# A change to a kernel

A Trainium2 kernel in Tile. Each change is traced through the code before it is run; then its result is given, and at the end why.

## The inputs

From the reference program:

~~~python
kernel_name = 'mk_conv_attn_hybrid_d4_conv_nhwc96_6cbbf9'
~~~

The reference program's inputs, by name, type and shape:

~~~text
x: float32 [4, 64, 64, 96]
L0_conv_W_in: float32 [384, 96]
L0_conv_conv_w: float32 [192, 192, 3, 3]
L0_conv_conv_b: float32 [192]
L0_conv_x_proj_w: float32 [38, 192]
L0_conv_dt_proj_w: float32 [192, 6]
L0_conv_dt_proj_b: float32 [192]
L0_conv_A_logs: float32 [192, 16]
L0_conv_Ds: float32 [192]
L0_conv_W_out: float32 [96, 192]
L1_conv_dw_kernel: float32 [3, 3, 1, 96]
L1_conv_dw_bias: float32 [96]
L1_conv_pw_kernel: float32 [1, 1, 96, 96]
L1_conv_pw_bias: float32 [96]
L1_conv_gamma: float32 [96]
L1_conv_beta: float32 [96]
L1_conv_moving_mean: float32 [96]
L1_conv_moving_var: float32 [96]
L2_attn_Wqkv: float32 [96, 288]
L2_attn_bqkv: float32 [288]
L2_attn_Wff: float32 [96, 96]
L2_attn_bff: float32 [96]
L2_ffn_W1: float32 [384, 96]
L2_ffn_b1: float32 [384]
L2_ffn_W2: float32 [96, 384]
L2_ffn_b2: float32 [96]
L3_attn_w1: float32 [192, 96]
L3_attn_bn1_gamma: float32 [192]
L3_attn_bn1_beta: float32 [192]
L3_attn_bn1_mean: float32 [192]
L3_attn_bn1_var: float32 [192]
L3_attn_r: float32 [192, 192]
L3_attn_i: float32 [192, 192]
L3_attn_rb: float32 [192]
L3_attn_ib: float32 [192]
L3_attn_w2: float32 [96, 192]
L3_attn_bn2_gamma: float32 [96]
L3_attn_bn2_beta: float32 [96]
L3_attn_bn2_mean: float32 [96]
L3_attn_bn2_var: float32 [96]
L3_ffn_W1: float32 [384, 96]
L3_ffn_b1: float32 [384]
L3_ffn_W2: float32 [96, 384]
L3_ffn_b2: float32 [96]
~~~

## The kernel

This version passes the check below. Parts that the changes do not touch are left out, as marked.

~~~python
from contextlib import ExitStack
from itertools import chain
import numpy as np
import concourse.bass as bass
import concourse.tile as tile
from concourse import mybir
from concourse._compat import with_exitstack
F32 = mybir.dt.float32
F16 = mybir.dt.float16
F8 = mybir.dt.float8e5
AF = mybir.ActivationFunctionType
ALU = mybir.AluOpType
PSUM = bass.MemoryType.PSUM
DRAM = bass.MemoryType.DRAM
NB = 4
HW = 64
L = HW * HW
C = 96
DI = 192
NS = 16
NG = DI // 8
RK = 6
BLK = 512
NBLK = L // BLK
# ... lines 25 to 29 left out
def tap_window(ky, kx, r0):
    dy, dx = ky - 1, kx - 1
    ra, rb = max(0, -dy - r0), min(RPB, HW - dy - r0)
    ca, cb = max(0, -dx), min(HW, HW - dx)
    return dy, dx, ra, rb, ca, cb
CH = 1024
NCH = L // CH
NEXT = "next"
LONG = "long"
class Region:
    def __init__(self, tc):
        self.tc, self.stack = tc, ExitStack()
    def sbuf(self, name):
        return self.stack.enter_context(self.tc.tile_pool(name=name, bufs=1, reuse_waits="tile"))
    def psum(self, name):
        return self.stack.enter_context(
            self.tc.tile_pool(name=name, bufs=1, space=PSUM, reuse_waits="tile")
        )
    def close(self):
        self.stack.close()
@with_exitstack
def layers(ctx: ExitStack, tc: tile.TileContext, a: dict, out):
    nc = tc.nc
    ca = ctx.enter_context(tc.tile_pool(name="a_const", bufs=1))
    cb = ctx.enter_context(tc.tile_pool(name="b_const", bufs=1))
    dr = ctx.enter_context(tc.tile_pool(name="dram", bufs=1, space=DRAM))
    ordered = [False]
    def const(name, shape, src, pool=None):
# ... lines 58 to 69 stand in the diff
    d4 = const("d4", [C, 2], a["ds"])
    nega = const("nega", [128, NG], a["a_logs"])
    nc.vector.tensor_scalar(d4, d4, 4.0, None, ALU.mult)
    nc.scalar.activation(nega, nega, AF.Exp)
    nc.vector.tensor_scalar(nega, nega, -1.0, None, ALU.mult)
    num = ca.tile([128, 4], F32, tag="num", name="num")
    for k, v in enumerate((1.0, -1.0, 1e-5, 1.5)):
        nc.vector.memset(num[:, k : k + 1], v)
    def dram(name, shape):
        return [dr.tile(shape, F32, tag=f"{name}{b}", name=f"{name}{b}") for b in range(NB)]
    delta_s = [dram("delta_s", [DI, L]), dram("deltaT_s", [DI, L])]
    du_s = [dram("du_s", [DI, L]), dram("duT_s", [DI, L])]
    bc_s = [dram("bc_s", [2 * NS, L]), dram("bcT_s", [2 * NS, L])]
    y_s = [dram("y_s", [DI, L]), dram("yT_s", [DI, L])]
    y2_s = dram("y2_s", [DI, L])
    ud_s = dram("ud_s", [DI, L])
    sz_s = dram("sz_s", [DI, L])
    x1 = dram("x1", [C, L])
    z_s = dram("z_s", [128, 3, N1 * N1])
    def natural_exp():
        ins = nc.scalar.preload_act_table_set("natural_log_exp_and_others")
        if not ordered[0]:
            tc.keep_in_program_order(ins)
    late = []
    def store(dst, src):
        late.append((dst, src))
    def flush():
        for dst, src in late:
# ... lines 98 to 149 stand in the diff
    us, xps, xbs, szs = {}, {}, {}, {}
    def bank_taker(pool, n):
        free = list(range(n))
        def take(name, rows=C, cols=BLK, held=()):
            while not free:
                yield NEXT
                if held:
                    yield from settle(held)
            k = free.pop(0)
            t = pool.tile([128, BLK], F32, tag=f"bank{k}", name=name)
            return t[:rows, :cols], lambda: free.append(k)
        return take
    def settle(held):
        while held:
            cost, f, args = held.pop()
            yield cost
            f(*args)
# ... lines 167 to 175 stand in the diff
        def project():
            stats = wk.tile([C, NBLK, 6], F32, tag="stats", name="stats")
            held = []
            for i in range(NBLK + 2):
                if i >= 2:
                    yield (0, 0, 0, 0.7)
                    nc.vector.bn_stats(stats[:, i - 2, :], held[i - 2])
                else:
# ... lines 184 to 190 stand in the diff
            gn = wk.tile([C, 4], F32, tag="gn", name="gn", bufs=2)
            pm, give = yield from take("pm", C, 1)
            nc.tensor.matmul(pm, lhsT=gavg, rhs=mv[:, 0:1], start=True, stop=True)
            yield NEXT
            yield (0.5, 0.3, 1, 0)
            nc.scalar.copy(gn[:, 2:3], pm)
            give()
            nc.gpsimd.tensor_tensor(gn[:, 3:4], mv[:, 0:1], gn[:, 2:3], ALU.subtract)
            nc.gpsimd.tensor_tensor(gn[:, 3:4], gn[:, 3:4], gn[:, 3:4], ALU.mult)
            nc.gpsimd.tensor_tensor(gn[:, 3:4], gn[:, 3:4], mv[:, 1:2], ALU.add)
            pv, give = yield from take("pv", C, 1)
            nc.tensor.matmul(pv, lhsT=gavg, rhs=gn[:, 3:4], start=True, stop=True)
            yield NEXT
            yield (0, 0, 0, 0.2)
            nc.vector.tensor_scalar(gn[:, 3:4], pv, 1e-5, None, ALU.add)
            give()
            yield NEXT
            yield LONG
            nc.scalar.activation(gn[:, 3:4], gn[:, 3:4], AF.Sqrt)
            natural_exp()
            yield NEXT
            yield (0, 0, 1, 0.2)
            nc.vector.reciprocal(gn[:, 0:1], gn[:, 3:4])
            nc.gpsimd.tensor_tensor(gn[:, 1:2], gn[:, 2:3], gn[:, 0:1], ALU.mult)
            nc.gpsimd.tensor_scalar(gn[:, 1:2], gn[:, 1:2], -1.0, None, ALU.mult)
            def load_x(i):
                _, lo, hi = rows_of(i)
                xb = wk.tile([C, RPB + 2, HW], F32, tag="xb", name="xb", bufs=2)
                nc.sync.dma_start(
                    xb[:, : hi - lo, :],
                    x[:, lo * HW : hi * HW].rearrange("p (r w) -> p r w", w=HW),
                )
                return xb
            nxt = load_x(0)
            for i in range(NBLK):
                yield from until(lambda: i - 2 < count("conv") and i - 2 < count("z"))
# ... lines 227 to 230 left out
                xb = xbs[b, i] = nxt
                nc.scalar.activation(
                    xb[:, :n, :], xb[:, :n, :], AF.Identity, scale=gn[:, 0:1], bias=gn[:, 1:2]
                )
                xp = xps[b, i] = wk.tile([C, 2, RPB + 2, HW], F32, tag="xp", name="xp", bufs=2)
                for c in range(2):
                    for ra, rb in ((0, 5), (5, n)):
                        p, give = yield from take("p_xp", C, (rb - ra) * HW)
                        yield (0.8, 0, 0, 0)
                        nc.tensor.matmul(
                            p, lhsT=w_in[:, c * C : (c + 1) * C], rhs=xb[:, ra:rb, :],
# ... lines 242 to 245 left out
                        nc.scalar.copy(xp[:, c, ra:rb, :], p.rearrange("p (r w) -> p r w", w=HW))
                        give()
                done["project", b] = i + 1
                if i + 1 < NBLK:
                    yield from until(lambda: i - 1 < count("z"))
                    yield (0, 0, 0, 0, 1)
# ... lines 252 to 262 stand in the diff
                    nc.tensor.matmul(
                        p, lhsT=w_in[:, DI + c * C : DI + (c + 1) * C],
                        rhs=xb[:, r0 - lo : r0 - lo + RPB, :], start=True, stop=True,
# ... lines 266 to 268 left out
                    nc.scalar.copy(sz[:, c, :], p)
                    give()
                done["z", b] = i + 1
        def convolve():
            for i in range(NBLK):
                yield from until(lambda: i < count("project"))
                r0, lo, hi = rows_of(i)
                xp = xps.pop((b, i))
                for oc in range(2):
                    p, give = yield from take("p_conv")
                    pr = p.rearrange("p (r w) -> p r w", w=HW)
                    todo = [(t, kc) for t in conv_taps() for kc in range(2)]
                    for k, ((ky, kx), kc) in enumerate(todo):
# ... lines 282 to 284 left out
                        at = r0 + dy - lo
                        nc.tensor.matmul(
                            pr[:, ra:rb, ca_:cb_],
                            lhsT=conv_w[:, kc, ky * 3 + kx, oc * C : (oc + 1) * C],
                            rhs=xp[:, kc, at + ra : at + rb, ca_ + dx : cb_ + dx],
# ... lines 290 to 297 stand in the diff
                    yield (0, 0.68, 0, 0)
                    nc.scalar.activation(
                        u[:, oc, :], p, AF.Identity, bias=conv_b[:, oc : oc + 1]
                    )
                    give()
                done["u", b] = i + 1
        def k2(name, rows=C):
            return wk.tile([rows, BLK], F32, tag=name, name=name, bufs=2 * deep)
        soft = []
        def gates():
            for i in range(NBLK):
                yield from until(lambda: i < count("u") and i < count("z"))
                cols = slice(i * BLK, (i + 1) * BLK)
                u = us[b, i]
                sz = szs.pop((b, i))
                yield LONG
                flush()
# ... lines 315 to 322 left out
                for c in range(2):
                    ud = k2("ud")
# ... lines 325 to 357 left out
        def scan_inputs():
            for k in range(2 * NBLK):
# ... lines 360 to 362 left out
                e, r, w, lg, u = soft.pop(0)
                yield (0, 0, 1.25, 0)
                flush()
                done["back", b] = k // 2
                nc.gpsimd.tensor_tensor(w, w, e, ALU.subtract)
                yield (0, 0, 1.25, 0)
                nc.gpsimd.tensor_tensor(r, r, lg, ALU.add)
                yield (0, 0, 1.25, 0)
                nc.gpsimd.tensor_tensor(r, r, w, ALU.subtract)
                store(delta_s[0][b][rows, cols], r)
                yield (0, 0, 1.25, 0, 1.6)
                flush()
                nc.gpsimd.tensor_tensor(u, r, u, ALU.mult)
                store(du_s[0][b][rows, cols], u)
                done["soft" + str(c), b] = i + 1
            yield NEXT
            flush()
# ... lines 380 to 394 stand in the diff
            nxt.append(load_terms(k))
        yield NEXT
        yield NEXT
        sums = {}
        used = set()
        def gate(k, p, give, sz):
            nc.vector.tensor_tensor(sz, p, sz, ALU.mult)
            give()
            sums[k] = sz
        def add_up():
            held = []
# ... lines 406 to 412 stand in the diff
                for j, x in enumerate(nxt.pop(0)):
                    nc.tensor.matmul(p, lhsT=ident[:C, :C], rhs=x, start=(j == 0), stop=(j == 2))
                yield from settle(held)
                held.append(((0, 0, 0, 0.7), gate, (k, p, give, sz)))
                yield NEXT
                if k + 1 + ahead < 2 * NBLK:
                    yield (0, 0, 0, 0, 2.4)
                    nxt.append(load_terms(k + 1 + ahead))
            yield from settle(held)
        yield ("beside", add_up())
# ... lines 423 to 430 stand in the diff
                if c == 0:
                    p, give = yield from take("p_out")
                yield (0.9, 0, 0, 0)
                y = sums.pop(2 * i + c)
                nc.tensor.matmul(p, lhsT=w_out[:, c, :], rhs=y, start=(c == 0), stop=(c == 1))
                used.add(2 * i + c)
            yield NEXT
            yield (0, 0, 0, 0.7)
            nc.vector.tensor_tensor(xr, p, xr, ALU.add)
            give()
            yield NEXT
# ... lines 442 to 454 stand in the diff
    setup = ExitStack()
    tmp = setup.enter_context(tc.tile_pool(name="b_setup", bufs=4))
    tps = setup.enter_context(tc.tile_pool(name="b_setup_psum", bufs=1, space=PSUM))
    def scratch(name, shape):
        return tmp.tile(shape, F32, tag="w_tmp", name=name)
    def rsqrt(t, eps):
        nc.vector.tensor_scalar(t, t, eps, None, ALU.add)
        nc.scalar.activation(t, t, AF.Sqrt)
        nc.vector.reciprocal(t, t)
    pw = const("pw", [C, C], a["pw"], cb)
    dw = const("dw", [C, 9], a["dw"], cb)
    l1v = const("l1v", [C, 6], a["l1v"], cb)
    taps = cb.tile([C, 9, C], F32, tag="taps", name="taps")
    for t in range(9):
        nc.vector.tensor_scalar(taps[:, t, :], pw, dw[:, t : t + 1], None, ALU.mult)
    l1s = cb.tile([C, 2], F32, tag="l1s", name="l1s")
# ... lines 471 to 495 left out
        for k, shape in (("b1", [128, 3]), ("b2", [C, 1])):
# ... lines 497 to 511 left out
    nc.vector.tensor_tensor(bn1["mean"], bn1["mean"], bn1["gamma"], ALU.mult)
# ... lines 513 to 539 left out
    def evacuate(dst, src, relu=False):
# ... lines 541 to 543 left out
        elif relu:
            nc.vector.tensor_scalar(dst, src, 0.0, None, ALU.max)
        else:
            nc.vector.tensor_copy(dst, src)
    def add_to(dst, src):
        (nc.gpsimd if ordered[0] else nc.vector).tensor_tensor(dst, dst, src, ALU.add)
    def rest(b, take, deep):
        outer = Region(tc)
        t = outer.sbuf(f"t{b}").tile([C, L], F32, tag="t", name="t")
        ready = {}
        def count(stage):
            return ready.get(stage, 0)
        def layer1(wk):
            x3 = x1[b].rearrange("p (r w) -> p r w", w=HW)
            def load(i):
                r0, lo, hi = rows_of(i)
# ... lines 560 to 565 stand in the diff
            def finish(i, p, give):
                nc.scalar.activation(
                    t[:, blk(i)], p, AF.Identity, scale=l1s[:, 0:1], bias=l1s[:, 1:2]
                )
                give()
# ... lines 571 to 583 stand in the diff
                    nc.tensor.matmul(
                        p3[:, ra:rb, ca_:cb_], lhsT=taps[:, ky * 3 + kx, :],
                        rhs=x[:, at + ra : at + rb, ca_ + dx : cb_ + dx],
# ... lines 587 to 590 left out
                held.append(((0, 0.68, 0, 0), finish, (i, p, give)))
            yield NEXT
            yield from settle(held)
        def layernorm(wk, hold, dst, source, result, previous=None):
            def half_of(h):
                half = range(h * NBLK // 2, (h + 1) * NBLK // 2)
                yield from until(lambda: count(source) > half[0])
                yield from until(lambda: h == 0 or (result, "var", 0) in ready)
                pv, give_v = yield from take("p_var", 128)
                held, squares = [], []
                def variance():
                    i, sq = squares.pop(0)
                    at = 32 * (i - half[0])
# ... lines 604 to 612 left out
                for i in half:
                    yield from until(lambda: count(source) > i)
                    pm, give = yield from take("p_mean", C, held=held)
# ... lines 616 to 638 left out
                nc.vector.scalar_tensor_tensor(w, pv, 1e-5, w, ALU.add, ALU.mult)
                give_v()
                ready[result, "var", h] = True
# ... lines 642 to 644 left out
                (nc.gpsimd if ordered[0] else nc.vector).tensor_tensor(y, y, w, ALU.mult)
                yield NEXT
                yield NEXT
                def scale(i, pr, give):
                    kept = {} if dst.dtype == F32 else {"saturate": False}
                    nc.vector.tensor_tensor(dst[:, blk(i)], hold[:, blk(i)], pr, ALU.mult, **kept)
                    give()
                    ready[result] = i + 1
                held = []
# ... lines 654 to 660 stand in the diff
                yield from settle(held)
            return [half_of(0), half_of(1)]
        def attention(wk, ln):
            yield from until(lambda: count("ln_a") > 0)
            pg, give_g = yield from take("p_gram", C + 1, C + 1)
            before = None
            def gram(i, lt):
                for j in range(4):
                    nc.tensor.matmul(
                        pg, lhsT=lt[:, j, :], rhs=lt[:, j, :],
                        start=(i == 0 and j == 0), stop=(i == NBLK - 1 and j == 3),
                    )
            for i in range(NBLK):
                yield from until(lambda: count("ln_a") > i)
# ... lines 675 to 677 left out
                for j in range(4):
                    at = i * BLK + j * 128
# ... lines 680 to 691 left out
                return wk.tile([rows, cols], F32, tag="at", name=name, bufs=5)
            step = (0.5, 0.3, 0, 0)
# ... lines 694 to 724 left out
            def add(i, p, give):
# ... lines 726 to 739 left out
        def feed_forward(wk, weights, q, source, result, write=None):
# ... lines 741 to 743 left out
            def first():
                for i in range(NBLK):
# ... lines 746 to 765 left out
                    h = wk.tile([128, 3, BLK], F8, tag="h8", name="h8", bufs=2)
                    engine.tensor_copy(h, y, saturate=False)
                    hs[i] = h
            def second():
                for i in range(NBLK):
                    yield from until(lambda: i in hs)
# ... lines 772 to 774 left out
                    h = hs.pop(i)
                    for j in range(3):
                        nc.tensor.matmul(
                            p, lhsT=w2[:, j, :], rhs=h[:, j, :], start=(j == 0), stop=(j == 2)
                        )
# ... lines 780 to 786 stand in the diff
                    engine.tensor_tensor(t[:, blk(i)], t[:, blk(i)], z, ALU.add)
                    if write is not None:
                        write(i)
                    ready[result] = i + 1
                yield NEXT
                flush()
            return [second(), first()]
        def filter_in(wk, ln):
            ln3 = ln.rearrange("p (n1 n2) -> p n1 n2", n2=N1)
            def third(hc):
                hs = slice(hc * N1, (hc + 1) * N1)
                yield from until(lambda: count("hb") >= hc)
                hb = wk.tile([128, N1, N1], F32, tag="hb", name="hb")
                z = wk.tile([128, N1, N1], F32, tag="z", name="z")
                def gate(k, p, give):
# ... lines 802 to 849 left out
        def filter_mid(wk, os_):
            def load(k0):
                z = wk.tile([128, 3, 4, N1], F32, tag="zl", name="zl", bufs=3)
                nc.sync.dma_start(
                    z.rearrange("p h k c -> p h (k c)"), z_s[b][:, :, k0 * N1 : (k0 + 4) * N1]
                )
                tw = wk.tile([128, 4, 128], F32, tag="tw", name="tw", bufs=3)
                nc.sync.dma_start(tw, a["dft2"][:, k0 : k0 + 4, :])
                return z, tw
            nxt = [load(0), load(4)]
# ... lines 860 to 870 left out
            for k0 in range(0, N1 + 4, 4):
                if k0 < N1:
# ... lines 873 to 887 left out
                    for j in range(4):
                        at = N1 * (j % 2)
# ... lines 890 to 935 left out
        def filter_out(wk, vs):
            t3 = t.rearrange("p (n1 n2) -> p n2 n1", n2=N1)
            def load(n0):
                tw = wk.tile([128, 4, N1], F32, tag="itw", name="itw", bufs=3 * deep)
                nc.sync.dma_start(tw, a["idft2"][:, n0 : n0 + 4, :])
                return tw
            nxt = [load(0), load(4), load(8)]
            yield NEXT
            yield NEXT
            def add(n0, p, give):
# ... lines 946 to 971 left out
        wk = mid.sbuf(f"mid{b}")
# ... lines 973 to 981 left out
        inner = Region(tc)
        yield [filter_in(inner.sbuf(f"filter_in{b}"), ln)], [inner, normal]
        wide, inner = Region(tc), Region(tc)
        os_ = wide.sbuf(f"os{b}").tile([128, N1, C], F32, tag="os", name="os")
        yield [filter_mid(inner.sbuf(f"filter_mid{b}"), os_), shift()], [inner]
        vs = wide.sbuf(f"vs{b}").tile([128, N1, C], F32, tag="vs", name="vs")
        yield [filter_turn(os_, vs)], []
        inner = Region(tc)
        yield [filter_out(inner.sbuf(f"filter_out{b}"), vs)], [inner, wide]
        def write(i):
            store(out[:, b * L + i * BLK : b * L + (i + 1) * BLK], t[:, blk(i)])
        last = Region(tc)
        wk = last.sbuf(f"last{b}")
        hold = wk.tile([C, L], F32, tag="hold", name="hold")
        q8 = wk.tile([C, L], F8, tag="q8", name="q8")
        ready["t4"] = NBLK
        yield [
# ... lines 999 to 1037 stand in the diff
        return slice(q * CH, (q + 1) * CH)
    halves = [(b, o) for b in range(NB) for o in ((0, 1) if b < NB - 1 else (1, 0))]
    phases = [(b, g, o) for b, o in halves for g in range(NG)]
    N = len(phases)
    dls, Bs, Ss, reps, pys, yss = {}, {}, {}, {}, {}, {}
    def load_delta(n, q):
        if n < N:
            b, g, o = phases[n]
            t = dls[n, q] = big.tile([128, CH], F32, tag="dl", name="dl", bufs=5)
            nc.sync.dma_start(
                t, delta_s[o][b][g * 8 : g * 8 + 8, chunk(q)].unsqueeze(0).broadcast_to([NS, 8, CH])
            )
    def load_du(n, q):
        if n < N:
            b, g, o = phases[n]
            t = Bs[n, q] = big.tile([128, CH], F32, tag="B", name="B", bufs=8)
# ... lines 1054 to 1072 left out
            pa = ps.tile([128, CH], F32, tag="pa", name="pa", bufs=2)
# ... lines 1074 to 1076 left out
    def reduce(n, half):
        if n < 0:
            return
        py = pys[n, half] = ps.tile([128, BLK], F32, tag="py", name="py")
        for j in range(4):
            q, k = 2 * half + j // 2, j % 2
            nc.tensor.matmul(
                py[32 * j : 32 * j + 32, :], lhsT=red, rhs=Ss[n, q][:, k * BLK : (k + 1) * BLK],
                start=True, stop=True,
            )
    def result(n, half):
        if n >= 0:
            ys = yss[n, half] = big.tile([128, BLK], F32, tag="ys", name="ys", bufs=2)
            nc.scalar.copy(ys, pys.pop((n, half)))
    def store_result(n, half):
        if n < 0:
            return
        b, g, o = phases[n]
        ys = yss.pop((n, half))
        for j in range(4):
            i = 4 * half + j
# ... lines 1098 to 1183 stand in the diff
        load_delta(0, q)
        times_b(0, q)
    for q in range(NCH):
        load_rep(0, 1, q)
        load_du(1, q)
    with tc.manual_schedule():
        ordered[0] = True
        pa = decay(0, 0)
        for n in range(N + 1):
            h = n // NG
            end = n == N
            for q in range(NCH):
# ... lines 1196 to 1198 left out
                    load_delta(n + 1, 0)
                if n % NG == 0 and 0 < n < N and q > 0:
                    load_rep(h, 1, q - 1)
# ... lines 1202 to 1212 stand in the diff
                if end:
                    continue
                s = Ss[n, q] = big.tile([128, CH], F32, tag="S", name="S", bufs=5)
                nc.vector.tensor_tensor_scan(
                    s, pa, Bs[n, q], Ss[n, q - 1][:, CH - 1 : CH] if q else 0.0, ALU.mult, ALU.add
                )
                if q < 3:
# ... lines 1220 to 1235 stand in the diff
                if k > 0:
                    load_du(n + 2, k - 1)
                if n % NG == NG - 2:
# ... lines 1239 to 1245 left out
                nc.vector.tensor_tensor_scan(
                    pa[:, ::-1], pa[:, ::-1], Bs[n, q][:, ::-1],
                    edge if k else 0.0, ALU.mult, ALU.add,
                )
                if k < 3:
                    edge = big.tile([128, 1], F32, tag="edge", name="edge", bufs=2)
                    nc.vector.tensor_copy(edge, pa[:, 0:1])
                nc.vector.tensor_tensor(Ss[n, q], Ss[n, q], pa, ALU.add)
                if k > 0:
                    times_c(n, q + 1)
                if k == 3:
# ... lines 1257 to 1272 stand in the diff
    f = lambda v: np.ascontiguousarray(v)
    cols = lambda v, n: f(v.reshape(n, -1).T)
    o = {}
    o["xT"] = f(i["x"].reshape(NB * L, C).T)
    o["w_inT"] = f(i["L0_conv_W_in"].T)
    w = i["L0_conv_conv_w"].reshape(DI, 2, C, 9)
    o["convT"] = f(w.transpose(2, 1, 3, 0))
    o["conv_b"] = cols(i["L0_conv_conv_b"], 2)
    o["xprojT"] = f(i["L0_conv_x_proj_w"].reshape(RK + 2 * NS, 2, C).transpose(2, 1, 0))
    o["dt_wT"] = f(i["L0_conv_dt_proj_w"].T)
    o["dt_b"] = cols(i["L0_conv_dt_proj_b"], 2)
    o["a_logs"] = f(i["L0_conv_A_logs"].reshape(NG, 8, NS).transpose(2, 1, 0).reshape(128, NG))
    o["ds"] = cols(i["L0_conv_Ds"], 2)
    o["w_outT"] = f(i["L0_conv_W_out"].reshape(C, 2, C).transpose(2, 1, 0))
    ch = np.arange(C) // 3
    o["gavg"] = (ch[:, None] == ch[None, :]).astype(np.float32) / np.float32(3)
    o["red"] = (np.arange(128)[:, None] % 8 == np.arange(32)[None, :]).astype(np.float32)
# ... lines 1290 to 1300 stand in the diff
    o["dw"] = f(i["L1_conv_dw_kernel"].reshape(9, C).T)
    o["l1v"] = f(
        np.stack(
# ... lines 1304 to 1308 left out
    o["wk_a"] = f(np.concatenate([w[:, C : 2 * C], v[None, C : 2 * C]]))
    o["wv_a"] = f(np.concatenate([w[:, 2 * C :], v[None, 2 * C :]]))
# ... lines 1311 to 1329 left out
    turn = lambda k: np.exp(2j * np.pi * (k % L) / L)
    def pairs(m, axis):
# ... lines 1332 to 1344 left out
def kernel(**inputs):
# ... lines 1346 to 1349 left out
    for name, v in host_layout({k: np.asarray(v) for k, v in inputs.items()}).items():
        arrays[f"in_{name}"] = v
        args[name] = nc.dram_tensor(
# ... lines 1353 to 1359 left out
~~~

## The check

Each version is built for the chip and then run in the instruction-level simulator with its race detector on. The run must end, and the outputs must be finite and agree with the reference within bounds. A version can fail by a data race, a semaphore race, a deadlock, NaN or inf, wrong values, a read of memory that it has not written, or a refusal by the build. The simulator fills memory that was never written with NaN and refuses most reads of bytes that still belong to an earlier tile. Tile gives a tile its slot at its first write; tiles of one tag take their slots in the order in which the code first writes them, while other ready work may be reordered; a deadlock over slots is found when the kernel is built.

## Change 1, to the kernel above

~~~diff
--- before.py
+++ after.py
@@ -58,12 +58,7 @@
         t = (pool or ca).tile(shape, F32, tag=name, name=name)
         nc.sync.dma_start(t, src)
         return t
-    gavg = const("gavg", [C, C], a["gavg"])
-    w_in = const("w_in", [C, 2 * DI], a["w_inT"])
-    conv_w = const("conv_w", [C, 2, 9, DI], a["convT"])
     conv_b = const("conv_b", [C, 2], a["conv_b"])
-    xproj = const("xproj", [C, 2, RK + 2 * NS], a["xprojT"])
-    dt_w = const("dt_w", [RK, DI], a["dt_wT"])
     dt_b = const("dt_b", [C, 2], a["dt_b"])
     w_out = const("w_out", [C, 2, C], a["w_outT"])
     red = const("red", [128, 32], a["red"])
@@ -98,52 +93,38 @@
             nc.sync.dma_start(dst, src)
         late.clear()
     done = {}
-    def turn(pool, pairs, roomy):
-        width = CH if roomy else CH // 4
+    def turn(side, pairs):
+        width = L // 16
         w = width // HW
-        def load(k):
-            src = pairs[k][0]
-            t = pool.tile([C, L], F32, tag="turn", name="turn", bufs=2 if roomy else 1)
-            nc.sync.dma_start(t[: src.shape[0], :], src)
-            return t
-        def copy(o, t, q):
-            nc.scalar.copy(
-                o.rearrange("p (w h) -> p w h", h=HW),
-                t.rearrange("p (h w) -> p w h", w=HW)[:, q * w : (q + 1) * w, :],
-            )
-        nxt = None
-        for k, (src, dst) in enumerate(pairs):
-            if nxt is None:
-                yield (0, 0, 0, 0, 6.3)
-                nxt = load(k)
-                for _ in range(5):
-                    yield NEXT
-            t, nxt = nxt, None
-            if roomy and k + 1 < len(pairs):
-                yield (0, 0, 0, 0, 6.3)
-                nxt = load(k + 1)
+        t = side[:, :L]
+        for src, dst in pairs:
             n = src.shape[0]
+            yield (0, 0, 0, 0, 6.3)
+            nc.sync.dma_start(t[:n, :], src)
+            for _ in range(5):
+                yield NEXT
             for q in range(L // width):
                 yield (0, 1.94 * width / CH, 0, 0, 6.3 * width / L)
+                o = side[:n, L + (q % 2) * width : L + (q % 2 + 1) * width]
+                nc.scalar.copy(
+                    o.rearrange("p (w h) -> p w h", h=HW),
+                    t[:n, :].rearrange("p (h w) -> p w h", w=HW)[:, q * w : (q + 1) * w, :],
+                )
+                store(dst[:, q * width : (q + 1) * width], o)
+                yield NEXT
                 flush()
-                o = pool.tile([C, width], F32, tag="turned", name="turned", bufs=3 if roomy else 2)
-                copy(o[:n, :], t[:n, :], q)
-                store(dst[:, q * width : (q + 1) * width], o[:n, :])
-                if not roomy:
-                    yield NEXT
-                    flush()
-                    yield NEXT
-        yield NEXT
-        flush()
     def halves_of(src, dst):
         return [(src[k * C : (k + 1) * C, :], dst[k * C : (k + 1) * C, :]) for k in range(2)]
-    def turns(pool, b, roomy):
+    def turns(side, b):
+        yield from until(lambda: done.get(("back", b), 0) == NBLK)
         pairs = [(bc_s[0][b], bc_s[1][b])]
         for s in (delta_s, du_s):
             pairs += halves_of(s[0][b], s[1][b])
-        yield from turn(pool, pairs, roomy)
-    def turn_back(pool, b, roomy):
-        yield from turn(pool, halves_of(y_s[1][b], y2_s[b]), roomy)
+        yield from turn(side, pairs)
+        done["turns", b] = True
+    def turn_back(side, b):
+        yield from until(lambda: ("columns", b) in done)
+        yield from turn(side, halves_of(y_s[1][b], y2_s[b]))
     def rows_of(i):
         r0 = RPB * i
         return r0, max(r0 - 1, 0), min(r0 + RPB + 1, HW)
@@ -167,9 +148,18 @@
     def until(ready):
         while not ready():
             yield NEXT
-    def before_scans(b, wk, take, deep=1, more=0, prev=None):
+    kept = []
+    def before_scans(b, wk, take, deep=1, prev=None):
         x = a["xT"][:, b * L : (b + 1) * L]
-        xs_tag = "xs" if more else "ud"
+        if prev is None:
+            kept[:] = [
+                const("gavg", [C, C], a["gavg"], wk),
+                const("w_in", [C, 2 * DI], a["w_inT"], wk),
+                const("conv_w", [C, 2, 9, DI], a["convT"], wk),
+                const("xproj", [C, 2, RK + 2 * NS], a["xprojT"], wk),
+                const("dt_w", [RK, DI], a["dt_wT"], wk),
+            ]
+        gavg, w_in, conv_w, xproj, dt_w = kept
         def count(stage):
             before = NBLK if prev is None else done[stage, prev]
             return done.get((stage, b), 0) + before - NBLK
@@ -184,7 +174,7 @@
                     yield NEXT
                 if i < NBLK:
                     yield (0, 0, 0, 0, 0.8)
-                    held.append(wk.tile([C, BLK], F32, tag=xs_tag, name="xs", bufs=2 * deep))
+                    held.append(wk.tile([C, BLK], F32, tag="ud", name="xs", bufs=2 * deep))
                     nc.sync.dma_start(held[i], x[:, i * BLK : (i + 1) * BLK])
             mv = wk.tile([C, 2], F32, tag="mv", name="mv")
             nc.vector.bn_aggr(mv, stats.rearrange("p a b -> p (a b)"))
@@ -252,11 +242,11 @@
                     nxt = load_x(i + 1)
         def project_z():
             for i in range(NBLK):
-                yield from until(lambda: (b, i) in xbs and i - deep - more < count("gate"))
+                yield from until(lambda: (b, i) in xbs and i - deep < count("gate"))
                 yield NEXT
                 r0, lo, hi = rows_of(i)
                 xb = xbs.pop((b, i))
-                sz = szs[b, i] = wk.tile([C, 2, BLK], F32, tag="sz", name="sz", bufs=deep + more)
+                sz = szs[b, i] = wk.tile([C, 2, BLK], F32, tag="sz", name="sz", bufs=deep)
                 for c in range(2):
                     p, give = yield from take("p_z")
                     yield (1, 0, 0, 0)
@@ -290,8 +280,8 @@
                             start=(k == 0), stop=(k == len(todo) - 1),
                         )
                     if oc == 0:
-                        yield from until(lambda: i - 2 - more < count("back"))
-                        u = us[b, i] = wk.tile([C, 2, BLK], F32, tag="u", name="u", bufs=2 + more)
+                        yield from until(lambda: i - 2 < count("back"))
+                        u = us[b, i] = wk.tile([C, 2, BLK], F32, tag="u", name="u", bufs=2)
                     else:
                         done["conv", b] = i + 1
                     yield NEXT
@@ -380,15 +370,16 @@
             done["back", b] = NBLK
             yield NEXT
         return [scan_inputs(), gates(), convolve(), project_z(), project()]
-    def post(wk, take, b, ahead):
-        def load(name, src, k, bufs):
+    def post(place, take, b, ahead):
+        yield from until(lambda: ("scans", b) in done)
+        def load(name, src, k):
             i, c = divmod(k, 2)
-            t = wk.tile([C, BLK], F32, tag=name, name=name, bufs=bufs)
+            t = place(name, k)
             nc.sync.dma_start(t, src[b][c * C : (c + 1) * C, i * BLK : (i + 1) * BLK])
             return t
         def load_terms(k):
             terms = (("y_in", y_s[0]), ("u_in", ud_s), ("y2_in", y2_s))
-            return [load(name, src, k, 1 + ahead) for name, src in terms]
+            return [load(name, src, k) for name, src in terms]
         nxt = []
         for k in range(1 + ahead):
             yield (0, 0, 0, 0, 2.4)
@@ -406,7 +397,7 @@
             for k in range(2 * NBLK):
                 yield from until(lambda: k < 2 or k - 2 in used)
                 yield (0, 0, 0, 0, 0.8)
-                sz = load("sz_in", sz_s, k, 2)
+                sz = load("sz_in", sz_s, k)
                 p, give = yield from take("p_y", C, held=held)
                 yield (2.4, 0, 0, 0)
                 flush()
@@ -423,8 +414,7 @@
         for i in range(NBLK):
             cols = slice(i * BLK, (i + 1) * BLK)
             p = None
-            flush()
-            xr = wk.tile([C, BLK], F32, tag="xr", name="xr", bufs=ahead)
+            xr = place("xr", i)
             nc.sync.dma_start(xr, a["xT"][:, b * L + i * BLK : b * L + (i + 1) * BLK])
             for c in range(2):
                 yield from until(lambda: 2 * i + c in sums)
@@ -442,13 +432,13 @@
             yield (0, 0.63, 0, 0, 1.6)
             nc.scalar.activation(xr, xr, AF.Relu)
             store(x1[b][:, cols], xr)
-        yield NEXT
-        flush()
-        yield NEXT
+            yield NEXT
+            flush()
+            done["x1", b] = i + 1
     ident = const("ident", [128, 128], a["ident"], cb)
     mean_w = const("mean_w", [C, 32], a["mean_w"], cb)
     centre = const("centre", [C, C], a["centre"], cb)
-    pick = const("pick", [128, 4, C], a["pick"], cb)
+    pick = const("pick", [128, C], a["pick"], cb)
     head_mask = const("head_mask", [C, C], a["head_mask"], cb)
     dft1 = const("dft1", [128, 2, N1], a["dft1"], cb)
     idft1 = const("idft1", [128, 2, N1], a["idft1"], cb)
@@ -560,6 +550,9 @@
                 x = wk.tile([C, RPB + 2, HW], F32, tag="x", name="x", bufs=2)
                 nc.sync.dma_start(x[:, : hi - lo, :], x3[:, lo:hi, :])
                 return x
+            def arrived(i):
+                return done.get(("x1", b), 0) >= min(i + 2, NBLK)
+            yield from until(lambda: arrived(0))
             nxt = load(0)
             yield NEXT
             held = []
@@ -571,13 +564,17 @@
                 ready["t1"] = i + 1
             for i in range(NBLK):
                 r0, lo, hi = rows_of(i)
-                x = nxt
+                if nxt is None:
+                    yield from until(lambda: arrived(i))
+                    nxt = load(i)
+                    yield NEXT
+                x, nxt = nxt, None
                 p, give = yield from take("p_l1", C, held=held)
                 p3 = p.rearrange("p (r w) -> p r w", w=HW)
                 for k, (ky, kx) in enumerate(conv_taps()):
                     if k % 3 == 0:
                         yield (2.4, 0, 0, 0, 0 if k else 1)
-                        if k == 0 and i + 1 < NBLK:
+                        if nxt is None and i + 1 < NBLK and arrived(i + 1):
                             nxt = load(i + 1)
                     dy, dx, ra, rb, ca_, cb_ = tap_window(ky, kx, r0)
                     at = r0 + dy - lo
@@ -654,7 +651,8 @@
                 for i in half:
                     pr, give = yield from take("p_rstd", C, held=held)
                     yield (1, 0, 0, 0)
-                    nc.tensor.matmul(pr, lhsT=pick[:, i - half[0], :], rhs=y, start=True, stop=True)
+                    at = slice(32 * (i - half[0]), 32 * (i - half[0]) + 32)
+                    nc.tensor.matmul(pr, lhsT=pick[at, :], rhs=y[at, :], start=True, stop=True)
                     yield from settle(held)
                     held.append(((0, 0, 0, 0.7), scale, (i, pr, give)))
                 yield NEXT
@@ -780,7 +778,7 @@
                     yield NEXT
                     yield (0, 1.1, 1.3, 0, 0.8 if write else 0)
                     flush()
-                    z = wk.tile([C, BLK], F16, tag="z16", name="z16", bufs=2)
+                    z = wk.tile([C, BLK], F16, tag="z16", name="z16")
                     nc.scalar.copy(z, p)
                     give()
                     nc.scalar.activation(z, z, AF.Identity, bias=b2)
@@ -999,39 +997,30 @@
             *feed_forward(wk, ffn3, q8, "q8_3", "t5", write),
             *layernorm(wk, hold, q8, "t4", "q8_3"),
         ], [last, outer]
-    def within(name, make):
+    def main_lane(take):
         region = Region(tc)
-        yield from make(region.sbuf(name))
-        yield NEXT
-        region.close()
-    def surroundings(b, take):
-        ahead = {0: (1, 2), 1: (3,)}.get(b, ())
-        def after():
-            yield from within(f"back{b}", lambda wk: turn_back(wk, b - 1, not ahead))
-            yield from within(f"post{b}", lambda wk: post(wk, take, b - 1, 1 if ahead else 2))
-        if b == 0:
-            yield [within("turn0", lambda wk: turns(wk, 0, True))], []
-            region = Region(tc)
-            wk = region.sbuf("pre12")
-            yield [
-                chain(*pair)
-                for pair in zip(*(before_scans(k, wk, take, 1, 1, j and ahead[0] or None) for j, k in enumerate(ahead)))
-            ], [region]
-        else:
-            region = Region(tc)
-            wk = region.sbuf(f"pre{ahead[0]}") if ahead else None
-            streams = [g for k in ahead for g in before_scans(k, wk, take)]
-            yield [after(), *streams], [region]
-        for k in ahead:
-            yield [within(f"turn{k}", lambda wk: turns(wk, k, True))], []
-        if b > 0:
-            yield from rest(b - 1, take, 1)
-    def last_back():
-        yield [within("back_last", lambda wk: turn_back(wk, NB - 1, True))], []
+        wk = region.sbuf("pre")
+        images = [before_scans(b, wk, take, prev=b - 1 if b > 1 else None) for b in range(1, NB)]
+        yield [chain(*parts) for parts in zip(*images)], [region]
+        for b in range(NB - 1):
+            yield from rest(b, take, 1)
+    def side_lane(take, side):
+        def place(name, k):
+            at = 8 if name == "xr" else 2 * ("y_in", "u_in", "y2_in", "sz_in").index(name) + k % 2
+            return side[:, at * BLK : (at + 1) * BLK]
+        steps = [turns(side, 0), turns(side, 1), turn_back(side, 0), post(place, take, 0, 1)]
+        steps += [turns(side, 2), turns(side, 3), turn_back(side, 1), post(place, take, 1, 1)]
+        steps += [turn_back(side, 2), post(place, take, 2, 1), turn_back(side, 3)]
+        for s in steps:
+            yield [s], []
     def tail():
         region = Region(tc)
         take = bank_taker(region.psum("tail_psum"), 8)
-        yield [within("tail_post", lambda wk: post(wk, take, NB - 1, 2))], []
+        inner = Region(tc)
+        wk = inner.sbuf("tail_post")
+        def place(name, k):
+            return wk.tile([C, BLK], F32, tag=name, name=name, bufs=3)
+        yield [post(place, take, NB - 1, 2)], [inner]
         yield from rest(NB - 1, take, 2)
         region.close()
     def chunk(q):
@@ -1098,86 +1087,96 @@
             nc.sync.dma_start(
                 y_s[o][b][g * 8 : g * 8 + 8, i * BLK : (i + 1) * BLK], ys[32 * j : 32 * j + 8, :]
             )
-    stages = []
-    streams = []
-    closing = []
+    lanes = []
+    class Lane:
+        def __init__(self, stages):
+            self.stages, self.streams, self.closing = stages, [], []
+        def live(self):
+            while not self.streams:
+                for r in self.closing:
+                    r.close()
+                self.closing = []
+                got = next(self.stages, None)
+                if got is None:
+                    return False
+                for g in got[0]:
+                    self.launch(g)
+                self.closing = got[1]
+            return True
+        def launch(self, gen):
+            s = [gen, None]
+            self.advance(s)
+            if s[1] is not None:
+                self.streams.append(s)
+        def advance(self, s):
+            s[1] = next(s[0], None)
+            while isinstance(s[1], tuple) and s[1][0] == "beside":
+                self.launch(s[1][1])
+                s[1] = next(s[0], None)
     credit = [0.0] * 5
     gains = [
-        (3, 1.6, 0.2, 0.4, 1), (3, 1.2, 0.8, 0.4, 1), (1, 1.8, 0.8, 0.4, 1), (3, 1.8, 0.8, 0.4, 1),
-        (3, 2.6, 2.2, 0.4, 1), (3, 2.0, 0.8, 0.4, 1), (3, 2.0, 0.8, 0.4, 1), (1, 2.0, 0.8, 0.4, 1),
+        (3, 1.6, 0.2, 0.8, 1.2), (3, 1.2, 0.8, 0.8, 1.2),
+        (1, 1.8, 0.8, 0.8, 1.2), (3, 1.8, 0.8, 0.8, 1.2),
+        (3, 2.6, 2.2, 0.8, 1.2), (3, 2.0, 0.8, 0.8, 1.2),
+        (3, 2.0, 0.8, 0.8, 1.2), (1, 2.0, 0.8, 0.8, 1.2),
     ]
     cap = (4.0, 3.4, 2.6, 1.4, 4.0)
-    def advance(s):
-        s[1] = next(s[0], None)
-        while isinstance(s[1], tuple) and s[1][0] == "beside":
-            launch(s[1][1])
-            s[1] = next(s[0], None)
-    def launch(gen):
-        s = [gen, None]
-        advance(s)
-        if s[1] is not None:
-            streams.append(s)
-    def begin(gens, regions):
-        for g in gens:
-            launch(g)
-        closing.extend(regions)
-    def stage():
-        while not streams:
-            for r in closing:
-                r.close()
-            closing.clear()
-            if not stages:
-                return False
-            got = next(stages[0], None)
-            if got is None:
-                stages.pop(0)
-            else:
-                begin(*got)
-        return True
     def pieces(step):
         for e in range(5):
             credit[e] = min(cap[e], credit[e] + gains[step][e])
-        if not stage():
-            return
-        for s in list(streams):
-            while s[1] is not None:
-                if s[1] == NEXT:
-                    advance(s)
-                    break
-                if s[1] == LONG:
-                    if step != 4:
+        for lane in list(lanes):
+            if not lane.live():
+                lanes.remove(lane)
+                continue
+            for s in list(lane.streams):
+                while s[1] is not None:
+                    if s[1] == NEXT:
+                        lane.advance(s)
                         break
-                    cost = (0, 5.0, 0, 0)
-                else:
-                    cost = s[1]
-                    if any(c > 0 and credit[e] < min(c, cap[e]) - 0.5 for e, c in enumerate(cost)):
-                        break
-                for e in range(len(cost)):
-                    credit[e] -= cost[e]
-                advance(s)
-            if s[1] is None:
-                streams.remove(s)
-    def drain():
+                    if s[1] == LONG:
+                        if step != 4:
+                            break
+                        cost = (0, 5.0, 0, 0)
+                    else:
+                        cost = s[1]
+                        if any(
+                            c > 0 and credit[e] < min(c, cap[e]) - 0.5 for e, c in enumerate(cost)
+                        ):
+                            break
+                    for e in range(len(cost)):
+                        credit[e] -= cost[e]
+                    lane.advance(s)
+                if s[1] is None:
+                    lane.streams.remove(s)
+    def drain(lanes):
         idle = 0
-        while stage():
+        lanes = list(lanes)
+        while lanes:
             idle += 1
-            assert idle < 3000, [(g[0].__name__, g[1], g[0].gi_frame.f_locals) for g in streams]
-            for s in list(streams):
-                while s[1] is not None:
-                    last = s[1]
-                    advance(s)
-                    if last == NEXT:
-                        break
-                if s[1] is None:
-                    streams.remove(s)
+            assert idle < 9000, [(g[0].__name__, g[1]) for x in lanes for g in x.streams]
+            for lane in list(lanes):
+                if not lane.live():
+                    lanes.remove(lane)
+                    continue
+                for s in list(lane.streams):
+                    while s[1] is not None:
+                        last = s[1]
+                        lane.advance(s)
+                        if last == NEXT:
+                            break
+                    if s[1] is None:
+                        lane.streams.remove(s)
     head = Region(tc)
-    begin(before_scans(0, head.sbuf("pre0"), bank_taker(head.psum("head_psum"), 8), 2), [head])
-    drain()
+    wk = head.sbuf("pre0")
+    take = bank_taker(head.psum("head_psum"), 8)
+    drain([Lane(iter([(before_scans(0, wk, take, 2), [head])]))])
     core = ExitStack()
     big = core.enter_context(tc.tile_pool(name="scan", bufs=1))
     ps = core.enter_context(tc.tile_pool(name="scan_psum", bufs=1, space=PSUM))
     beside = Region(tc)
     take = bank_taker(beside.psum("beside_psum"), 3)
+    side = big.tile([C, 9 * BLK], F32, tag="side", name="side")
+    lanes += [Lane(side_lane(take, side)), Lane(main_lane(take))]
     for q in range(NCH):
         load_rep(0, 0, q)
         load_du(0, q)
@@ -1202,11 +1201,10 @@
                 later = decay(n, q + 1) if q < 3 else decay(n, 2)
                 if q == 0:
                     times_c(n - 1, 0)
+                if q == 1:
                     result(n - 1, 1)
-                if q == 1:
+                if q == 2:
                     store_result(n - 1, 1)
-                if q == 3:
-                    result(n - 1, 0)
                 times_b(n + 1, q)
                 if q == 2:
                     reduce(n - 1, 0)
@@ -1220,16 +1218,21 @@
                     pa = later
                 pieces(q)
             if end:
+                result(n - 1, 0)
                 store_result(n - 1, 0)
                 break
             if n % NG == 0 and n > 0:
                 load_rep(h, 1, 3)
-            if n % (2 * NG) == 1:
-                stages.append(surroundings(phases[n][0], take))
-            if n == N - NG + 1:
-                stages.append(last_back())
+            if n % NG == 1 and n > 1:
+                b, o = halves[h - 1]
+                if o == 1:
+                    done["columns", b] = True
+                if o == 1 and b < NB - 1:
+                    done["scans", b] = True
             for k, q in enumerate(reversed(range(NCH))):
                 if k == 0:
+                    result(n - 1, 0)
+                if k == 1:
                     store_result(n - 1, 0)
                 if k < 3:
                     load_delta(n + 1, 1 + k)
@@ -1257,16 +1260,15 @@
                     reduce(n, 1)
                 pieces(4 + k)
             pa = later
-            if n % (2 * NG) == 2 * NG - 4:
-                b = phases[n][0] + 1
-                if b < NB:
-                    assert done.get(("back", b), 0) == NBLK, (n, done)
-        drain()
+            if n % NG == NG - 4 and h + 1 < len(halves):
+                b, o = halves[h + 1]
+                assert done.get(("turns", b)) if o else done.get(("back", b)) == NBLK, (n, done)
+        done["scans", NB - 1] = True
+        drain(lanes)
     ordered[0] = False
     beside.close()
     core.close()
-    stages.append(tail())
-    drain()
+    drain([Lane(tail())])
 def kernel_body(tc: tile.TileContext, a: dict, out):
     layers(tc, a, out)
 def host_layout(i):
@@ -1290,11 +1292,7 @@
     o["ident"] = np.eye(128, dtype=np.float32)
     o["mean_w"] = np.full((C, 32), 1.0 / C, np.float32)
     o["centre"] = (np.eye(C) - 1.0 / C).astype(np.float32)
-    o["pick"] = f(
-        np.broadcast_to(
-            (np.arange(128)[:, None] == 32 * np.arange(4)[None, :])[:, :, None], (128, 4, C)
-        ).astype(np.float32)
-    )
+    o["pick"] = f(np.broadcast_to((np.arange(128) % 32 == 0)[:, None].astype(np.float32), (128, C)))
     head = np.arange(C) // 16
     o["head_mask"] = (head[:, None] == head[None, :]).astype(np.float32) * np.float32(16**-0.5)
     o["pw"] = f(i["L1_conv_pw_kernel"].reshape(C, C))
~~~

### Trace

1. Hunks in order.
- `gavg`, `w_in`, `conv_w`, `xproj`, `dt_w` leave `a_const` and become `kept`, loaded into `wk` when `prev is None`.
- `turn` works on one tile `side`: `t = side[:, :L]`, two `o` slices, `width = L // 16`. `turns` and `turn_back` gain `until` gates on `done`.
- `xs` always uses tag `ud`; `sz` has `bufs=deep`, `u` has `bufs=2`.
- `post` takes buffers from `place`, flushes per block and sets `done["x1", b]`.
- `pick` becomes `[128, C]`; `layer1` loads wait on `arrived`; the `p_rstd` matmul uses 32-row slices; `z16` drops to one buffer.
- `main_lane`, `side_lane` and `Lane` replace the stage list; `gains` change; `side` is `[C, 9 * BLK]` in `scan`.
- `result` and `store_result` move; `columns`, `scans` and `turns` flags and a new assert appear; host `pick` changes.

2. Do the slices fit `side`? It has 9·512 = 4608 columns. `width` = 256, `w` = 4. `o` covers 4096:4352 (even q) or 4352:4608 (odd q). In `place`, `y_in` takes slots 0/1, `u_in` 2/3, `y2_in` 4/5, `sz_in` 6/7, `xr` 8 (4096:4608). All are in bounds.

3. Is a slice of `side` overwritten before its store is traced? At q=0 the copy writes `o`, `store` queues it, and `yield NEXT` then `flush()` emits the DMA before q=1. At q=15 the flush also precedes the next pair's `dma_start(t[:n, :], src)`. For `bc_s`, n = 32 rows are both written and read. All accesses are to one tile, and Tile derives read and write dependencies from the trace, so each overwrite follows the earlier read.

4. Slots in `post` with ahead=1. Terms 0 and 1 are loaded first. At trip k the three matmuls read slot k%2, and then `load_terms(k + 2)` refills it. `sz` for k waits on `k - 2 in used`, which is set after the `w_out` matmul reads `sums`. `xr` for block i+1 is loaded after block i's `flush()`. At k=15 no load follows. Each lane stage holds one step, so `turn` and `post` never interleave on `side`.

5. Are `y_s` reads traced after the writes? Within phase n, `store_result(n - 1, 1)` is at forward q=2 and `store_result(n - 1, 0)` at reverse k=1. Flags are set at `n % NG == 1`, one phase after the half's last stores. `halves` ends (2,0),(2,1),(3,1),(3,0): `columns` for b=0 comes at n=49, for b=3 at n=169. `scans` for b=3 is set after the loop. `turn_back(b)` precedes `post(b)` in `steps`, which covers `y2_s`. No read comes early.

6. The single `py` slot and the two `ys` slots. The order is `reduce(n-1,1)` (end of phase n-1), `result(n-1,1)` at q=1, `store_result` and `reduce(n-1,0)` at q=2, `result(n-1,0)` at k=0, `reduce(n,1)` at k=3. Each `py` is copied out before the next is written. At `end`, `result(n - 1, 0)` precedes its store. For n=0 the guards return early.

7. The `kept` tiles. Image 0 loads them into `pre0`, closed with `head`. `main_lane` calls `before_scans` for b=1 (`prev=None`, reload into `pre`), then b=2 and b=3 reuse them. `before_scans` returns a list, so the unpacking runs at the call. `[head]` closes only after its streams end. `count` with `prev` reads `done[stage, prev]` by direct index; chained streams finish their own stage of `prev` first, but another stage's key may be read early. The old code chained only images 1 and 2; now image 3 reads keys of image 2. Image 3's `project` starts after image 2's `project` has passed `until(... count("conv") ... count("z"))` at i=7, so those keys exist. For `project_z`, i=7 of image 2 needs `7 - 1 < count("gate")`, so that key exists. `convolve` needs `5 < count("back")`. No missing key arises in the printed lines.

8. Tag `ud` shared by `xs` and `ud` with chained images, `bufs=2`. Previously the chain used tag `xs`. Image 2's `project` now allocates `xs` while image 1's `gates` still allocates `ud`. Trace: at i, `bn_stats` reads `held[i - 2]`, then `held[i]` is written; so two `xs` tiles are always live in trace order. Suppose `gates` writes a `ud` tile between `xs[i]` and the `bn_stats` of `xs[i-1]`. Both slots hold `xs[i-1]` and `xs[i]`, so the `ud` write needs a release by a `bn_stats` traced later. Inside `tc.manual_schedule()` with `ordered[0] = True`, this matters if the `ud` writer sits on VectorE ahead of that `bn_stats`, or if the `bn_stats` depends on something behind it. The writer of `ud` is in lines 325 to 357, left out.

9. Does that overlap occur? `project` of image 1 ends after i=7, when `gates` is still around block 5 to 7, since it needs `count("u")`. The chain starts image 2's `project` at once with no gate before the `xs` loads. Its stats loop advances within one `pieces` call as credit allows: VectorE gains 0.8 and `bn_stats` costs 0.7, DMA gains 1.2 and the load costs 0.8. It takes roughly eight to ten steps, about one phase. `gates` needs `LONG`, granted once per phase at step 4, so one gate block per phase falls within or near that window. Overlap is likely.

10. Consequence of step 9. `bn_stats` of `xs[i-1]` depends only on its own DMA, already traced, and on VectorE queue order. If the `ud` writer is GpSimd or ScalarE, it waits for that `bn_stats`, and a cycle needs a VectorE instruction between them that depends on that engine's later work. Scan-loop VectorE work between two `pieces` calls reads `pa` from `decay` and `Bs` from `times_b`, whose engines are left out. A slot deadlock is possible here, not shown.

11. The new matmul. `lhsT=pick[at, :]` and `rhs=y[at, :]` start at partitions 0, 32, 64, 96 with K=32; output `pr` is 96 partitions from 0. The Trainium skill, "TensorE: Matmul & The Clock Gate", allows row tile positions at 0/32/64/96 matching operand starts, which these do. Each `pr` is its own bank tile, so different row tiles do not share a live bank. Host `pick` has ones at row 32j, so each output row equals `y[32j]`, as before. The shape of `y` is left out; `pv` has 128 rows.

12. `arrived(i)` needs min(i+2, 8) blocks: block 0 reads rows 0 to 8, two blocks; block 7 needs 8. `done["x1", b]` is set after `flush()`. The condition `nxt is None` loads once per trip. `z16` with one buffer is read by the add before the next allocation.

13. Space and asserts. `side` adds 18432 bytes to `scan`, replacing `turn` pools of 18 to 44 KiB; the weights leave `a_const`. The total cannot be formed. `turns(0)` has five pairs of about 22 steps, near 14 phases, against the assert at n=20. `turns(3)` must end by n=140 (h+1=6), after image 3's `back`; credit contention decides it and cannot be run by hand.

14. Weighing. No fault is certain. The possible ones rank: the assert on `turns` or SBUF space at build, then a slot deadlock on tag `ud` (step 10). The riskiest new access is the reuse of `side` slots, closed by `yield from until(lambda: k < 2 or k - 2 in used)` and the per-block `flush()`. The forecast is a pass, with moderate confidence.

Verdict before the run: it passes the check (chance of passing: 60 in 100).

### Result

The version deadlocked.

~~~text
DeadlockException: Deadlock detected!
Tile xs_6830 (needed by I-6831, InstDMACopy from kernel.py::178) is waiting for a slot of tag 'ud' of pool 'pre' (bufs=2); all of that tag's slots are held by ud_6823, ud_6825.
Tile pa_6868 (needed by I-6869, InstActivation from kernel.py::1064) is waiting for a slot of tag 'pa' (without tag= or offset=, a tile's tag is its name) of pool 'scan_psum' (bufs=2); all of that tag's slots are held by pa_6837, pa_6854.
Tile p_z_6885 (needed by I-6886, InstMatmult from kernel.py::253) is waiting for a slot of tag 'bank0' of pool 'beside_psum' (bufs=1); all of that tag's slots are held by p_dt_6864.
If the tiles on a line above must be live at the same time, raise bufs= for their tag or give some of them another tag.
  line 1354, in kernel: with tile.TileContext(nc) as tc:
~~~

## Trying a fix

Steps 8 to 10 suspected tag `ud`, but with `ud` waiting for `xs`. The message shows the reverse: `xs_6830`, the DMA of line 178, waits in pool `pre` for `ud_6823` and `ud_6825`. The change dropped `xs_tag` and set `tag="ud", name="xs"` in a pool whose images are chained. An image's `project` then starts while the previous image's `gates` still fill both slots, whose last uses are traced later, likely the queued stores. Under `tc.manual_schedule()` the load cannot wait for those, and `pa_6868` and `p_z_6885` starve behind it. `load_x(0)` has the same gap on `xb`. A repair must start the loads after the previous image's last use of `ud`. `done["back", b] = NBLK` follows its final `flush()`, so one wait covers both tags without the space of a new tag.

~~~diff
--- before.py
+++ after.py
@@ -165,4 +165,5 @@
             return done.get((stage, b), 0) + before - NBLK
         def project():
+            yield from until(lambda: count("back") >= 0)
             stats = wk.tile([C, NBLK, 6], F32, tag="stats", name="stats")
             held = []
~~~

With no predecessor `count("back")` is 0, so images 0 and 1 start at once. Images 2 and 3 start only when the previous image has finished and flushed, so neither `xs` nor `xb` meets its tiles. The key exists, because convolution block 5 needed it. No space is added. The new risk is lateness: image 2 must finish by n = 92 and `turns(3)` by n = 140, which leaves room. A hidden fault in `rest` or the lanes weighs more. Chance of passing: 72 in 100.

The patched version passed the check.

The run confirms that the wait removes the deadlock; the patched version was not run on a chip. The patch cures the fault but adds more order than needed: it gives up all overlap of statistics and projection with the previous image. The stores as last uses were a guess at left-out lines, and that `pa_6868` and `p_z_6885` starve behind the load is an inference that rests on such lines too. "A repair must start the loads after" is too strong: a separate `xs` tag would also part the tiles, space permitting. The `xb` gap was not tested alone.

## Why change 1 failed

A tile's first write needs a free slot of its tag. The message fits a schedule under `tc.manual_schedule()` in which each engine keeps its traced order: `pa_6854` and `p_dt_6864`, numbered after the stuck load, already hold slots. A first write that waits for a slot then holds back the later work of its own engine, so the use that frees the slot must not depend on that work. In `pre`, `deep` is 1, so `bufs=2 * deep` gives two slots.

In the passing kernel the chained pair used tag `xs`. Images without a chain finished their statistics before their own `gates` began.

On a chip. The build stops while the instructions are being ordered, so no program exists and nothing reaches a chip.

The trace in hindsight. Steps 8 and 9 found the shared tag and the missing gate before the `xs` loads, and these hold. Step 8 tested one direction only: "Both slots hold `xs[i-1]` and `xs[i]`, so the `ud` write needs a release". Its "two `xs` tiles are always live in trace order" is false: none is live before the first load.

Step 10 examined the writer of `ud` and VectorE order, never what frees a `ud` slot. Its "depends only on its own DMA, already traced" treated the `xs` load as settled, yet a traced load still needs a slot. The printed code pointed there: two slots, `k2("ud")` inside `for c in range(2)`, `store` deferring to `flush()`, stores and the `xs` load all on `nc.sync`, and `project` after `gates` in the stream list.

Step 14 forecast a pass after step 9's "Overlap is likely", with no line closing the risk. It called the reuse of `side` slots the riskiest new access, but the message names no `side` tile.

The asserts and SBUF space, which step 14 ranked first, did not stop the failing version. The patched version passed with the asserts untouched and no line changed for space.

To carry over. When a change makes two concurrently traced streams share a pool tag and the engines keep their traced order, test both directions: for each kind of tile filling all slots, find its last use and check whether that use is traced after the other stream's first write and is itself queued behind that write on the same engine, or depends, directly or through another engine, on work queued behind it. Deferred stores count as last uses.
